# A change to a kernel

A Trainium2 kernel in raw Bass. Each change is traced through the code before it is run; then its result is given, and at the end why.

## The inputs

From the reference program:

~~~python
kernel_name = 'mk_prb_d1_jaxref_r2_cbaa89'
_drawn_inputs = setup_inputs
def setup_inputs(seed: int=0):
    np.random.seed(seed)
    _w = jnp.asarray
    def _L0_attn_setup():
        import jax, jax.numpy as jnp
        import numpy as np
        import math
        D_MODEL = 512
        NUM_HEADS = 16
        D_HEAD = D_MODEL // NUM_HEADS
        N_FREQ = D_HEAD // 2 + 1
        COMPRESSION_RATIO = 0.5
        def _spectral_filter(t, mask):
            tf = jnp.fft.rfft(t, axis=-1)
            tf = tf * mask
            return jnp.fft.irfft(tf, n=t.shape[-1], axis=-1).astype(t.dtype)
        key = jax.random.key(seed)
        k_x, k_qkv, k_out, k_b, k_m = jax.random.split(key, 5)
        B, S = (2, 1024)
        x = jax.random.normal(k_x, (B, S, D_MODEL), dtype=jnp.float32)
        w_qkv = jax.random.normal(k_qkv, (D_MODEL, 3 * D_MODEL), dtype=jnp.float32) / math.sqrt(D_MODEL)
        w_out = jax.random.normal(k_out, (D_MODEL, D_MODEL), dtype=jnp.float32) / math.sqrt(D_MODEL)
        b_out = jax.random.normal(k_b, (D_MODEL,), dtype=jnp.float32) * 0.01
        init_logit = math.log(COMPRESSION_RATIO / (1.0 - COMPRESSION_RATIO))
        mask_logits = init_logit + 0.1 * jax.random.normal(k_m, (N_FREQ,), dtype=jnp.float32)
        return {'x': x, 'w_qkv': w_qkv, 'w_out': w_out, 'b_out': b_out, 'mask_logits': mask_logits}
    _L0_attn_in = _L0_attn_setup()
    def _L0_ffn_setup():
        import jax, jax.numpy as jnp
        import numpy as np
        EXPERT_NUM = 8
        CAPACITY = 100
        key = jax.random.key(seed)
        k1, k2, k3 = jax.random.split(key, 3)
        B, S, H, E = (8, 1024, 512, EXPERT_NUM)
        x = jax.random.normal(k1, (B, S, H), dtype=jnp.float32)
        w_gate = jax.random.normal(k2, (H, E), dtype=jnp.float32) * 0.02
        w_expert = jax.random.normal(k3, (H, H), dtype=jnp.float32) * 0.02
        b_expert = jnp.zeros((H,), dtype=jnp.float32)
        return {'x': x, 'w_gate': w_gate, 'w_expert': w_expert, 'b_expert': b_expert}
    _L0_ffn_in = _L0_ffn_setup()
    _d = {'L0_attn_x': _L0_attn_in['x'], 'L0_attn_w_qkv': _L0_attn_in['w_qkv'], 'L0_attn_w_out': _L0_attn_in['w_out'], 'L0_attn_b_out': _L0_attn_in['b_out'], 'L0_attn_mask_logits': _L0_attn_in['mask_logits'], 'L0_ffn_w_gate': _L0_ffn_in['w_gate'], 'L0_ffn_w_expert': _L0_ffn_in['w_expert'], 'L0_ffn_b_expert': _L0_ffn_in['b_expert']}
    _x0 = _d['L0_attn_x']
    _d['L0_attn_x'] = jax.random.normal(jax.random.fold_in(jax.random.key(seed), 1), (4, 2048, 512), dtype=_x0.dtype)
    del _x0
    return _d
def setup_inputs(seed=0):
    import zlib
    import numpy as np
    out = dict(_drawn_inputs(seed))
    spreads = {'L0_ffn_b_expert': (0.0, 0.8)}
    factors = {'L0_attn_b_out': 6.026, 'L0_attn_mask_logits': 49.429, 'L0_ffn_w_gate': 6.028}
    for name, (base, spread) in spreads.items():
        noise = np.random.default_rng([zlib.crc32(name.encode()), seed]).standard_normal(out[name].shape)
        drawn = base * np.exp(spread * noise) if base else spread * noise
        out[name] = jnp.asarray(drawn.astype(out[name].dtype))
    for name, factor in factors.items():
        out[name] = (out[name] * factor).astype(out[name].dtype)
    return out
~~~

## The kernel

This version passes the check below. Parts that the changes do not touch are left out, as marked.

~~~python
from contextlib import ExitStack
import concourse.bass as bass
from concourse import mybir
F32 = mybir.dt.float32
F16 = mybir.dt.float16
BF16 = mybir.dt.bfloat16
ALU = mybir.AluOpType
ACT = mybir.ActivationFunctionType
AX = mybir.AxisListType
P = 128
CH = 512
EXPERTS = 8
CAPACITY = 100
EPS = 1e-5
XSCALE = 2.0 ** 10
WTOP = 2.0 ** 14
VSCALE = 2.0 ** 5
MSCALE = 256.0
def attention_and_experts_kernel(nc, x, w_qkv, w_out, b_out, mask_logits, w_gate, w_expert, b_expert,
                                 ident_c, basis_c, prefix_c, rank_c, token_c, place_c, out):
    B, S, D = x.shape
    DH = 32
    NF = mask_logits.shape[0]
    HQ = P // DH
    QUADS = D // P
    KB = D // P
    TT = CH // P
    CPB = S // CH
    NCH = B * CPB
    QB = B * QUADS
    NT = B * S // P
    STEPS = S // P
    UNITS = QB * CPB
    SCALE = float(DH) ** -0.5
# ... lines 35 to 37 left out
    qk_dram = nc.dram_tensor("qk_scratch", (QB, 2, CPB, 2, P, CH), F16).ap()
    v_dram = nc.dram_tensor("v_scratch", (QB, CPB, P, TT, P), F32).ap()
    base_dram = nc.dram_tensor("base_scratch", (B * S, D), F32).ap()
    inv_dram = nc.dram_tensor("inverse_scratch", (UNITS, HQ, CH), F32).ap()
    a_dram = nc.dram_tensor("attn_scratch", (UNITS, P, CH), F32).ap()
    with ExitStack() as whole:
        def keep(name, shape, dt):
            return whole.enter_context(nc.sbuf_tensor(name, shape, dt))
# ... lines 46 to 56 left out
        with ExitStack() as attention:
            k_max = attention.enter_context(nc.sbuf_tensor("k_max", [3 * DH, HQ, CPB, CH], F16))
            q_max = attention.enter_context(nc.sbuf_tensor("q_max", [3 * DH, 2, HQ, CH], F16))
            part = attention.enter_context(nc.sbuf_tensor("part", [P, 2, HQ * TT * CPB // 2], F32))
            mx = [attention.enter_context(nc.psum_tensor(f"mx{i}", [P, 2 * CH], F32)) for i in range(2)]
# ... lines 62 to 64 left out
def project(nc, g):
    D, DH, NF, HQ, QUADS, KB, TT, CPB, NCH = (g[k] for k in ("D", "DH", "NF", "HQ", "QUADS", "KB", "TT", "CPB", "NCH"))
    B = g["B"]
    ident, logits = g["ident"], g["logits"]
    MB = 2 * D // P
    QK_RING, V_RING, MM_RING = 4, 2, 4
    PRODUCTS = [(0, 0), (0, 1), (1, 0)]
    GROUPS = MB + TT
    with ExitStack() as ctx:
        def sb(name, shape, dt):
            return ctx.enter_context(nc.sbuf_tensor(name, shape, dt))
        def pb(name, shape, dt):
            return ctx.enter_context(nc.psum_tensor(name, shape, dt))
        def sem(name):
            return ctx.enter_context(nc.semaphore(name))
# ... lines 80 to 151 left out
        PAIRS = NCH // 2
# ... lines 153 to 157 left out
        WEIGHT_LOADS = 3
        with nc.Block() as block:
            @block.gpsimd
            def _(pool):
                x_view = g["x_rows"].rearrange("(i u t p) d -> i u p t d", u=2, t=TT, p=P)
                nc.gpsimd.dma_start(xs[:, 0, :, :], x_view[0, 0]).then_inc(x_in[0], 16)
                for n, (a, b) in enumerate(((0, 2), (2, 4))):
                    pool.wait_ge(w_maxed, n + 1)
                    nc.gpsimd.partition_all_reduce(w_top[:, a:b], w_max[:, a:b], P, bass.bass_isa.ReduceOp.max).then_inc(w_topped, 1)
                    if n == 0:
                        nc.gpsimd.dma_start(xs[:, 1, :, :], x_view[0, 1]).then_inc(x_in[1], 16)
                with pool.Fori(1, PAIRS) as i:
                    for u in range(2):
                        pool.wait_ge(x_turned, i * 2 + (u + 1))
                        nc.gpsimd.dma_start(xs[:, u, :, :], x_view[i, u]).then_inc(x_in[u], 16)
            @block.sync
            def _(sp):
                sp.dma_start(ident[:, :], g["ident_c"]).then_inc(ident_in, 16)
                sp.dma_start(w_qkv_sb[:, :, :], g["w_qkv"].rearrange("(j p) n -> p j n", p=P)).then_inc(weights_in, 16)
                sp.dma_start(basis[:, :], g["basis_c"]).then_inc(weights_in, 16)
                sp.wait_ge(zeroed, 1)
                sp.dma_start(w_gate_sb[:, :, 0:EXPERTS], g["w_gate"].rearrange("(j p) n -> p j n", p=P)).then_inc(weights_in, 16)
                for dst, src in ((g["b_out_sb"][:, :], g["b_out"].partition_broadcast(P)), (g["prefix"][:, :], g["prefix_c"]),
                                 (g["rank"][:, :], g["rank_c"]), (g["token_part"][:, :, :], g["token_c"]), (g["place"][:, :], g["place_c"])):
                    sp.dma_start(dst, src).then_inc(consts_in, 16)
                sp.wait_ge(consts_in, 5 * 16)
                for s in (*qk_stored, *v_stored):
                    sp.sem_inc(s, 16)
                x_view, base_view = (t.rearrange("(b c r) d -> b c r d", b=B, c=CPB) for t in (g["x_rows"], g["base_dram"]))
                with sp.Fori(0, B) as b:
                    with sp.Fori(0, CPB // 2) as ci:
                        for u in range(2):
                            c = b * CPB + ci * 2 + u
                            ch = ci * 2 + u
                            for m in range(MB):
                                sp.wait_ge(lo_ready, c * MB + (m + 1))
                                dst = g["qk_dram"].rearrange("(b q) k c l p t -> b q k c p l t", b=B)[b, m % QUADS, m // QUADS, ch]
                                sp.dma_start(dst, qk_out[:, m % QK_RING, :, :]).then_inc(qk_stored[m % QK_RING], 16)
                            sp.dma_start(base_view[b, ch], x_view[b, ch]).then_inc(copied, 16)
                            for t in range(TT):
                                sp.wait_ge(v_ready, c * TT + (t + 1 + TT))
                                dst = g["v_dram"].rearrange("(b q) c p t n -> b c t p q n", b=B)[b, ch, t]
                                sp.dma_start(dst, v_out[:, t % V_RING, :].rearrange("p (q n) -> p q n", q=QUADS)).then_inc(v_stored[t % V_RING], 16)
                for s in qk_stored:
                    sp.wait_ge(s, 16 * (1 + NCH * MB // QK_RING))
                for s in v_stored:
                    sp.wait_ge(s, 16 * (1 + NCH * TT // V_RING))
                sp.wait_ge(copied, 16 * NCH)
            @block.scalar
            def _(act):
                act.sem_inc(lg_ready, 1)
                ml = g["mask_logits"].rearrange("(f o) -> f o", o=1)
                for h in range(HQ):
                    act.dma_start(mask[h * DH:h * DH + NF, 0:1], ml).then_inc(mask_in, 16)
                    act.dma_start(mask[h * DH + NF:(h + 1) * DH, 0:1], ml[1:NF - 1, :]).then_inc(mask_in, 16)
                act.wait_ge(eps_set, 1)
                act.sem_inc(v_ready, TT)
                def high_half(halves, w, n):
                    nc.scalar.activation(halves[:, 0], w, ACT.Copy, scale=w_scale[:, n:n + 1]).then_inc(w_split, 1)
                def deviation(c):
                    act.wait_ge(aggregated, c + 1)
                    nc.scalar.activation(std[:, :], mean_var[:, :, 1], ACT.Sqrt, bias=eps[:, 0:1], scale=XSCALE ** -2).then_inc(std_ready, 1)
                def turned(c, u):
                    for j in range(KB):
                        act.wait_ge(xt_made, c * KB + (j + 1))
                        nc.scalar.activation(xt[:, u, 0, j, :], xt_ps[j % 2][:, :], ACT.Copy).then_inc(xt_high, 1)
                def chunk(c, u, more):
                    act.wait_ge(lg_made, c + 1)
                    act.wait_ge(lt_made, c + 1)
                    nc.scalar.activation(lg_sb[:, :], lg_ps[:, :], ACT.Copy, scale=w_inv[:, 1:2]).then_inc(lg_ready, 1)
                    for m in range(MB):
                        act.wait_ge(mm_done, c * GROUPS + (m + 1))
                        act.wait_ge(qk_stored[m % QK_RING], (c * (MB // QK_RING) + (m // QK_RING + 1)) * 16)
                        nc.scalar.activation(qk_out[:, m % QK_RING, 0, :], mm[m % MM_RING][:, :], ACT.Copy,
                                             scale=w_inv[:, 2 + m // QUADS:3 + m // QUADS]).then_inc(hi_ready, 1)
                        if m == 5 and more:
                            deviation(c + 1)
                    if more:
                        turned(c + 1, 1 - u)
                    for t in range(TT):
                        act.wait_ge(mm_done, c * GROUPS + (MB + t + 1))
                        act.wait_ge(v_stored[t % V_RING], (c * (TT // V_RING) + (t // V_RING + 1)) * 16)
                        nc.scalar.activation(v_out[:, t % V_RING, :], mm[(MB + t) % MM_RING][:, :], ACT.Copy, scale=VSCALE / (WTOP * XSCALE)).then_inc(v_ready, 1)
                deviation(0)
                turned(0, 0)
                act.wait_ge(mask_in, 2 * HQ * 16)
                nc.scalar.activation(mask[:, 1:2], mask[:, 0:1], ACT.Exp, scale=-1.0).then_inc(mask_exp, 1)
                for m in range(MB):
                    act.wait_ge(wf_made, m + 1)
                    nc.scalar.activation(w_filt[:, :, m * P:(m + 1) * P],
                                         mm[m % 2][:, :].rearrange("p (j n) -> p j n", j=KB), ACT.Copy).then_inc(wf_ready, 1)
                    if m == 2:
                        act.wait_ge(scaled, 1)
                        high_half(v_w, w_qkv_sb[:, :, 2 * D:3 * D], 0)
                        high_half(gate_w, w_gate_sb[:, :, :], 1)
                act.wait_ge(scaled, 2)
                for n in range(2):
                    high_half(qk_w[:, :, :, n * D:(n + 1) * D], w_filt[:, :, n * D:(n + 1) * D], 2 + n)
                act.wait_ge(ratio_ready, 1)
                nc.scalar.activation(balance[:, 1:2], balance[:, 0:1], ACT.Sqrt).then_inc(root_ready, 1)
                act.wait_ge(w_balanced, 1)
                with act.Fori(0, PAIRS - 1) as i:
                    chunk(i * 2, 0, True)
                    chunk(i * 2 + 1, 1, True)
                chunk(NCH - 2, 0, True)
                chunk(NCH - 1, 1, False)
# ... lines 264 to 269 left out
                def low_halves(c, u):
                    for j in range(KB):
                        dve.wait_ge(xt_high, c * KB + (j + 1))
                        nc.vector.tensor_tensor(xt[:, u, 1, j, :], xt_ps[j % 2][:, :], xt[:, u, 0, j, :], ALU.subtract).then_inc(xt_ready, 1)
# ... lines 274 to 308 left out
                def after(ins):
                    steps[0] += 1
                    ins.then_inc(dve_step, 1)
                    dve.wait_ge(dve_step, steps[0])
                def largest(n, w):
                    return nc.vector.tensor_reduce(out=w_max[:, n:n + 1], in_=w, op=ALU.max, axis=AX.XY, apply_absolute_value=True)
# ... lines 315 to 322 left out
                def low_half(halves, w, n):
                    dve.wait_ge(w_split, n + 1)
                    return nc.vector.scalar_tensor_tensor(out=halves[:, 1], in0=w, scalar=w_scale[:, n:n + 1], in1=halves[:, 0],
                                                          op0=ALU.mult, op1=ALU.subtract)
# ... lines 327 to 423 left out
                def turn_weights(m):
                    if m >= 2:
                        pe.wait_ge(wt_ready, m - 1)
                    for j in range(KB):
                        last = nc.tensor.transpose(xt_ps[m % 2][:, j * P:(j + 1) * P], w_qkv_sb[:, j, m * P:(m + 1) * P], ident[:, :])
                    last.then_inc(wt_made, 1)
# ... lines 430 to 448 left out
def route(nc, g):
    NT, KB, D = g["NT"], g["KB"], g["D"]
    N_TOKENS = NT * P
    logits, ident, prefix, rank, token_part, place = (g[k] for k in ("logits", "ident", "prefix", "rank", "token_part", "place"))
    GATE_PARTS = 3
    GROUPS = g["HQ"] * g["TT"] * g["CPB"] // 2
    PER_EXPERT = GROUPS // EXPERTS
    FIELDS = 2 + GATE_PARTS
    with ExitStack() as ctx:
        def sb(name, shape, dt):
            return ctx.enter_context(nc.sbuf_tensor(name, shape, dt))
        def pb(name, shape, dt):
            return ctx.enter_context(nc.psum_tensor(name, shape, dt))
        def sem(name):
            return ctx.enter_context(nc.semaphore(name))
# ... lines 464 to 533 left out
        def wide(a):
            return a.unsqueeze(2).to_broadcast(shape)
        with nc.Block() as block:
            @block.sync
            def _(sp):
                sp.dma_start(w_out_sb[:, :, :], g["w_out"].rearrange("(j p) n -> p j n", p=P)).then_inc(w_out_in, 16)
                sp.dma_start(w_exp_sb[:, :, :], g["w_expert"].rearrange("(j p) n -> p j n", p=P)).then_inc(w_exp_in, 16)
                sp.dma_start(b_exp_sb[:, :], g["b_expert"].partition_broadcast(P)).then_inc(w_exp_in, 16)
                load_queries(sp, g, g["q_max"][:, 0, :, :], 0, 0, queries_in)
                for h in range(g["HQ"]):
                    load_head_for_maxima(sp, g, 0, h, keys_in)
                sp.wait_ge(w_out_in, 16)
                sp.wait_ge(w_exp_in, 32)
            @block.gpsimd
            def _(pool):
                nc.gpsimd.memset(x_slot[:, :, :], 0.0).then_inc(cleared, 1)
                pool.wait_ge(cleared, 1)
                pool.wait_ge(w_maxed, 1)
                nc.gpsimd.partition_all_reduce(w_top[:, :], w_max[:, :], P, bass.bass_isa.ReduceOp.max).then_inc(w_topped, 1)
                pool.wait_ge(indexed, 1)
                for e in range(EXPERTS):
                    pool.indirect_dma_start(x_slot[:, e, :], None, g["x_rows"], bass.IndirectOffsetOnAxis(index[:, e:e + 1], 0),
                                            bounds_check=N_TOKENS - 1, oob_is_err=False).then_inc(gathered[e], 16)
                for e in range(EXPERTS):
                    pool.wait_ge(weighed, e + 1)
                    pool.indirect_dma_start(g["base_dram"], bass.IndirectOffsetOnAxis(index[:, e:e + 1], 0), o_slot[:, e % 2, :], None,
                                            bounds_check=N_TOKENS - 1, oob_is_err=False).then_inc(scattered[e % 2], 16)
                for s in scattered:
                    pool.wait_ge(s, 16 * EXPERTS // 2)
            @block.scalar
            def _(act):
                act.wait_ge(shifted, 1)
                nc.scalar.activation(probs[:, :, :], work[:, :, :], ACT.Exp).then_inc(exp_ready, 1)
                act.wait_ge(aggregated, 1)
                nc.scalar.activation(std[:, :], mean_var[:, :, 1], ACT.Sqrt, bias=eps[0:CAPACITY, 0:1]).then_inc(std_ready, 1)
                for e in range(EXPERTS):
                    act.wait_ge(turned, e + 1)
                    if e >= 2:
                        act.wait_ge(product, e - 1)
                    nc.scalar.activation(xt_slot[:, e % 2, :, :],
                                         turn_ps[e % 2][:, 0:KB * CAPACITY].rearrange("p (j n) -> p j n", j=KB), ACT.Copy).then_inc(turned_sb, 1)
            @block.tensor
            def _(pe):
                pe.wait_ge(chosen, 1)
                rhs = onehot16[:, :, :].rearrange("p t e -> p (t e)")
                nc.tensor.matmul(here_ps[:, :], prefix16[:, :], rhs, start=True, stop=True)
                nc.tensor.matmul(all_ps[:, :], all16[:, :], rhs, start=True, stop=True).then_inc(counted, 1)
                pe.wait_ge(listed, 1)
                for t in range(NT):
                    last = nc.tensor.matmul(slot_ps[0:CAPACITY, 0:FIELDS * EXPERTS], at_place[:, t, :],
                                            to_slot[:, t, :, :].rearrange("p k e -> p (k e)"), start=(t == 0), stop=(t == NT - 1))
                last.then_inc(queued, 1)
                def turn(e):
                    pe.wait_ge(normalised, e + 1)
                    if e >= 2:
                        pe.wait_ge(turned_sb, e - 1)
                    for j in range(KB):
                        last = nc.tensor.transpose(turn_ps[e % 2][:, j * CAPACITY:(j + 1) * CAPACITY], xn_slot[:, e, j * P:(j + 1) * P],
                                                   ident[0:CAPACITY, 0:CAPACITY])
                    last.then_inc(turned, 1)
                pe.wait_ge(w_exp_in, 32)
                pe.wait_ge(queries_in, 3 * 16)
                pe.wait_ge(keys_in, g["HQ"] * 3 * 16)
                turn(0)
                for e in range(EXPERTS):
                    if e + 1 < EXPERTS:
                        turn(e + 1)
                    pe.wait_ge(turned_sb, e + 1)
                    if e >= 2:
                        pe.wait_ge(weighed, e - 1)
                    for j in range(KB):
                        last = nc.tensor.matmul(prod_ps[e % 2][0:CAPACITY, :], xt_slot[:, e % 2, j, :], w_exp_sb[:, j, :],
                                                start=(j == 0), stop=(j == KB - 1))
                        if j == KB - 1:
                            last.then_inc(product, 1)
                        for n in range(e * PER_EXPERT + j * PER_EXPERT // KB, e * PER_EXPERT + (j + 1) * PER_EXPERT // KB):
                            if n >= 2:
                                pe.wait_ge(first_max_read, n - 1)
                            scores_for_maxima(nc, g, g["mx"][n % 2], 0, n).then_inc(first_max_done, 1)
            @block.vector
            def _(dve):
                steps = [0]
                def after(ins):
                    steps[0] += 1
                    ins.then_inc(dve_step, 1)
                    dve.wait_ge(dve_step, steps[0])
                V = nc.vector
# ... lines 621 to 691 left out
                after(last)
                for e in range(EXPERTS):
                    last = V.bn_aggr(mean_var[:, e, :], stats[:, e, :])
                last.then_inc(aggregated, 1)
                dve.wait_ge(std_ready, 1)
                after(V.reciprocal(rstd[:, :], std[:, :]))
                for e in range(EXPERTS):
                    V.tensor_scalar(xn_slot[:, e, :], x_slot[:, e, :], mean_var[:, e, 0:1], rstd[:, e:e + 1],
                                    ALU.subtract, ALU.mult).then_inc(normalised, 1)
                for e in range(EXPERTS):
                    for n in range(e * PER_EXPERT, (e + 1) * PER_EXPERT):
                        dve.wait_ge(first_max_done, n + 1)
                        V.reduce_max(g["part"][:, 0, n:n + 1], g["mx"][n % 2][:, :], AX.X).then_inc(first_max_read, 1)
                        if n == e * PER_EXPERT and e:
                            finish(e - 1)
                finish(EXPERTS - 1)
def load_halves(sp, dst, src, order, loaded):
    rows = dst.shape[0] // len(order)
    for r, half in enumerate(order):
        sp.dma_start(dst[r * rows:(r + 1) * rows], src[half]).then_inc(loaded, 16)
def load_head_for_maxima(sp, g, qb, h, loaded):
    src = g["qk_dram"][qb, 1].rearrange("c l (h d) t -> l h d c t", h=g["HQ"])
    load_halves(sp, g["k_max"][:, h, :, :], [src[0, h], src[1, h]], (0, 0, 1), loaded)
def load_queries(sp, g, dst, qb, c, loaded):
    src = g["qk_dram"][qb, 0, c].rearrange("l (h d) t -> l d h t", h=g["HQ"])
    load_halves(sp, dst, [src[0], src[1]], (0, 1, 0), loaded)
def scores_for_maxima(nc, g, bank, u, n):
    h, j, half = n // (2 * g["TT"]), n // 2 % g["TT"], n % 2
    for k in range(2):
        last = nc.tensor.matmul(bank[:, k * CH:(k + 1) * CH], g["q_max"][:, u, h, j * P:(j + 1) * P], g["k_max"][:, h, 2 * half + k, :],
                                start=True, stop=True)
    return last
def attend(nc, g):
    QB, CPB, STEPS, UNITS, HQ, DH, SCALE = (g[k] for k in ("QB", "CPB", "STEPS", "UNITS", "HQ", "DH", "SCALE"))
    ident = g["ident"]
    qk_dram, v_dram, a_dram, inv_dram = g["qk_dram"], g["v_dram"], g["a_dram"], g["inv_dram"]
    k_max, q_max, part, mx = g["k_max"], g["q_max"], g["part"], g["mx"]
    TT = CH // P
    QT = CH // P
    KROWS = 3 * DH
    XROWS = KROWS + 2
    RP = 8
    GR = HQ * QT * (CPB // 2)
    EXPS = HQ * STEPS
    ON_DVE = [5, 8, 11]
    ON_PE = ["sum", 14, 15]
    ON_POOL = [s for s in range(STEPS) if s not in ON_DVE + ON_PE]
    ADDS = len(ON_POOL) - 1
    DVE_ADDS_AT = [24, 26, 28, 30]
    INVERT_AT = 15
    DIVIDE_AT = 6
    READ_SUMS_AT = 10
    READ_DENOMINATORS_AT = 11
    ORDER = ("GGVSSGSSGSGSASSGGSSCSGSGSVSSGGSSVSSGGSSVSGSGSVSGSGSVSGSGSVSSGGSSVSSGGSSVGSSVSSG"
             "GSSVSSGGSSVSSVSSGGSSVSSGGSSVSSASSTASVS")
    assert [ORDER.count(k) for k in "SGVACT"] == [EXPS, GR, STEPS, len(ON_PE), 1, 1]
    FREE_GR, FREE_PV, FREE_EX = 2 * GR, STEPS, 2
    with ExitStack() as ctx:
        def sb(name, shape, dt):
            return ctx.enter_context(nc.sbuf_tensor(name, shape, dt))
        def pb(name, shape, dt):
            return ctx.enter_context(nc.psum_tensor(name, shape, dt))
        def sem(name):
            return ctx.enter_context(nc.semaphore(name))
        k_exp = sb("k_exp", [XROWS, CPB, HQ, CH], F16)
        q_exp = sb("q_exp", [XROWS, 2, HQ, CH], F16)
        v_sb = sb("v_sb", [P, CPB, TT, P], F32)
        probs = sb("probs", [P, RP, HQ, CH], F32)
        acc = sb("acc", [P, 2, HQ, CH], F32)
        dve_acc = sb("dve_acc", [P, HQ, CH], F32)
        ones = sb("ones", [P, DH], F32)
        row_max = sb("row_max", [P, GR // 2], F32)
        max_hi = sb("max_hi", [HQ * QT, 2, P], F16)
        max_lo = sb("max_lo", [HQ * QT, 2, P], F16)
        o_sb = sb("o_sb", [P, 2, CH], F32)
        d_sb = sb("d_sb", [P, 2, CH], F32)
        d_dense = sb("d_dense", [P, HQ * CH // P], F32)
        inv_dense = sb("inv_dense", [P, HQ * CH // P], F32)
        inv_sb = sb("inv_sb", [P, 2, CH], F32)
        a_sb = sb("a_sb", [P, 2, CH], F32)
        ex = [pb(f"ex{i}", [P, CH], F32) for i in range(2)]
        o_ps = pb("o_ps", [P, CH], F32)
        d_ps = pb("d_ps", [P, CH], F32)
        ones_set = sem("ones_set")
        kmax_in = [sem(f"kmax_in{h}") for h in range(HQ)]
        qmax_in = [sem(f"qmax_in{u}") for u in range(2)]
        qexp_in = [sem(f"qexp_in{u}") for u in range(2)]
        kv_in = [sem(f"kv_in{h}") for h in range(2)]
        rows_in = [sem(f"rows_in{u}") for u in range(2)]
        stored = [sem(f"stored{u}") for u in range(2)]
        mx_done = sem("mx_done")
        mx_read = sem("mx_read")
        row_ready = sem("row_ready")
        row_turned = sem("row_turned")
        hi_made = sem("hi_made")
        lo_made = sem("lo_made")
        ex_done = sem("ex_done")
        p_ready = sem("p_ready")
        pv_done = sem("pv_done")
        on_pe = sem("on_pe")
        on_dve = sem("on_dve")
        dense_in = sem("dense_in")
        inv_stored = sem("inv_stored")
        inv_in = sem("inv_in")
        on_pool = sem("on_pool")
        d_done = sem("d_done")
        o_read = sem("o_read")
        d_read = sem("d_read")
        inverted = sem("inverted")
        divided = sem("divided")
        with nc.Block() as block:
            @block.sync
            def _(sp):
                def load_kmax(qb, h):
                    load_head_for_maxima(sp, g, qb, h, kmax_in[h])
                def load_qmax(qb, c):
                    load_queries(sp, g, q_max[:, c % 2, :, :], qb, c, qmax_in[c % 2])
                def load_qexp(qb, c):
                    load_queries(sp, g, q_exp[0:KROWS, c % 2, :, :], qb, c, qexp_in[c % 2])
                def load_kv(qb, half):
                    for c in (2 * half, 2 * half + 1):
                        src = qk_dram[qb, 1, c].rearrange("l (h d) t -> l d h t", h=HQ)
                        load_halves(sp, k_exp[0:KROWS, c, :, :], [src[0], src[1]], (0, 0, 1), kv_in[half])
                        sp.dma_start(v_sb[:, c, :, :], v_dram[qb, c]).then_inc(kv_in[half], 16)
                def rows(qb, c):
                    v = qb * CPB + c
                    sp.wait_ge(lo_made, v + 1)
                    for r, src in ((KROWS, max_hi), (KROWS + 1, max_lo)):
                        dst = q_exp[r:r + 1, c % 2, :, :].rearrange("o h (j q) -> o (h j) q", q=P)
                        sp.dma_start(dst, src[:, c % 2, :]).then_inc(rows_in[c % 2], 16)
                def store(v, u):
                    sp.wait_ge(divided, v + 3)
                    sp.dma_start(a_dram[v], a_sb[:, u, :]).then_inc(stored[u], 16)
                def denominators(v, u):
                    sp.wait_ge(d_read, v + 2)
                    for h in range(HQ):
                        sp.dma_start(d_dense[h * DH:(h + 1) * DH, :], d_sb[h * DH:h * DH + 1, u, :].rearrange("o (r n) -> o r n", r=DH)).then_inc(dense_in, 16)
                    sp.wait_ge(inverted, v + 3)
                    sp.dma_start(inv_dram[v].rearrange("h (r n) -> (h r) n", r=DH), inv_dense[:, :]).then_inc(inv_stored, 16)
                    sp.wait_ge(inv_stored, v * 16 + 16)
                    for h in range(HQ):
                        sp.dma_start(inv_sb[h * DH:(h + 1) * DH, u, :], inv_dram[v, h].partition_broadcast(DH)).then_inc(inv_in, 16)
                def quad(qb, before, more):
                    for c in range(CPB):
                        v = qb * CPB + c
                        sp.wait_ge(o_read, v + 1)
                        load_qexp(qb, c)
                        if c >= 2 or before:
                            denominators(v - 2, c % 2)
                        if c + 1 < CPB or more:
                            sp.wait_ge(mx_read, v * GR + (FREE_GR))
                            if c + 1 < CPB:
                                load_qmax(qb, c + 1)
                            else:
                                load_qmax(qb + 1, 0)
                                for h in range(HQ):
                                    sp.wait_ge(mx_read, v * GR + (FREE_GR + (h + 1) * GR // HQ))
                                    load_kmax(qb + 1, h)
                        if c == 0:
                            sp.wait_ge(pv_done, v * STEPS + (FREE_PV - STEPS // 2))
                            load_kv(qb, 0)
                        rows(qb, c)
                        if c == 0:
                            sp.wait_ge(o_read, v + 2)
                            load_kv(qb, 1)
                        if c >= 2 or before:
                            store(v - 2, c % 2)
                for s in stored:
                    sp.sem_inc(s, 16)
                for s in (*kmax_in, qmax_in[0]):
                    sp.sem_inc(s, 3 * 16)
                quad(0, False, True)
                with sp.Fori(1, QB - 1) as qb:
                    quad(qb, True, True)
                quad(QB - 1, True, False)
                denominators(UNITS - 2, 0)
                denominators(UNITS - 1, 1)
                store(UNITS - 2, 0)
                store(UNITS - 1, 1)
                for s in stored:
                    sp.wait_ge(s, 16 * (1 + UNITS // 2))
            @block.vector
            def _(dve):
                dve.sem_inc(mx_read, FREE_GR + GR)
                dve.sem_inc(inverted, 2)
                dve.sem_inc(on_dve, len(DVE_ADDS_AT))
                nc.vector.memset(ones[:, :], 1.0)
                nc.vector.memset(k_exp[KROWS:XROWS, :, :, :], MSCALE).then_inc(ones_set, 1)
                def invert(v):
                    dve.wait_ge(dense_in, v * (HQ * 16) + HQ * 16)
                    nc.vector.reciprocal(inv_dense[:, :], d_dense[:, :]).then_inc(inverted, 1)
                def add(v, u, piece):
                    k, heads = piece // 2 + 1, slice(piece % 2 * 2, piece % 2 * 2 + 2)
                    s = ON_DVE[k]
                    dve.wait_ge(p_ready, v * EXPS + (FREE_EX + HQ * s + heads.stop))
                    if piece == 0:
                        dve.wait_ge(on_pe, v * len(ON_PE) + 1)
                    if k > 1:
                        dve.wait_ge(on_dve, v * len(DVE_ADDS_AT) + (len(DVE_ADDS_AT) + piece - 1))
                    a = dve_acc[:, heads, :] if k > 1 else probs[:, (u * STEPS + ON_DVE[0]) % RP, heads, :]
                    nc.vector.tensor_tensor(dve_acc[:, heads, :], a, probs[:, (u * STEPS + s) % RP, heads, :], ALU.add).then_inc(on_dve, 1)
                def maxima(v, u, before, grouped=True):
                    for n in range(GR if grouped else 0):
                        if n == INVERT_AT and before:
                            invert(v - 2)
                        if n in DVE_ADDS_AT:
                            add(v - 1, 1 - u, DVE_ADDS_AT.index(n))
                        dve.wait_ge(mx_done, v * GR + (n + 1))
                        nc.vector.reduce_max(part[:, u, n:n + 1], mx[(u * (GR + 1) + n) % 2][:, :], AX.X).then_inc(mx_read, 1)
                    dve.wait_ge(mx_read, v * GR + (GR + FREE_GR))
                    nc.vector.tensor_tensor(row_max[:, :], part[:, u, 0:GR:2], part[:, u, 1:GR:2], ALU.max).then_inc(row_ready, 1)
                    turned = mx[(u * (GR + 1) + GR) % 2][0:HQ * QT, 0:P]
                    dve.wait_ge(row_turned, v + 1)
                    nc.vector.tensor_scalar(max_hi[:, u, :], turned, -1.0 / MSCALE, None, ALU.mult).then_inc(hi_made, 1)
                    dve.wait_ge(hi_made, v + 1)
                    nc.vector.scalar_tensor_tensor(out=max_lo[:, u, :], in0=turned, scalar=-1.0 / MSCALE, in1=max_hi[:, u, :],
                                                   op0=ALU.mult, op1=ALU.subtract).then_inc(lo_made, 1)
                maxima(0, 0, False, grouped=False)
                maxima(1, 1, False)
                with dve.Fori(1, UNITS // 2) as i:
                    maxima(i * 2, 0, True)
                    maxima(i * 2 + 1, 1, True)
                invert(UNITS - 2)
                for piece in range(len(DVE_ADDS_AT)):
                    add(UNITS - 1, 1, piece)
                invert(UNITS - 1)
            @block.gpsimd
            def _(pool):
                pool.sem_inc(on_pool, ADDS)
                pool.sem_inc(divided, 2)
                def divide(v, v2, u):
                    pool.wait_ge(o_read, v + 3)
                    pool.wait_ge(inv_in, v * (HQ * 16) + HQ * 16)
                    pool.wait_ge(stored[u], v2 * 16 + 16)
                    nc.gpsimd.tensor_tensor(a_sb[:, u, :], o_sb[:, u, :], inv_sb[:, u, :], ALU.mult).then_inc(divided, 1)
                def unit(v, v2, u, before):
                    pool.wait_ge(d_done, v + 1)
                    for n, s in enumerate(ON_POOL[1:]):
                        pool.wait_ge(p_ready, v * EXPS + (FREE_EX + HQ * (s + 1)))
                        a = probs[:, ON_POOL[0] + u * STEPS % RP, :, :] if n == 0 else acc[:, u, :, :]
                        if n:
                            pool.wait_ge(on_pool, v * ADDS + (ADDS + n))
                        nc.gpsimd.tensor_tensor(acc[:, u, :, :], a, probs[:, (u * STEPS + s) % RP, :, :], ALU.add).then_inc(on_pool, 1)
                        if n == DIVIDE_AT and before:
                            divide(v - 1, v2 - (1 - u), 1 - u)
                unit(0, 0, 0, False)
                unit(1, 0, 1, True)
                with pool.Fori(1, UNITS // 2) as i:
                    unit(i * 2, i, 0, True)
                    unit(i * 2 + 1, i, 1, True)
                divide(UNITS - 1, UNITS // 2 - 1, 1)
            @block.scalar
            def _(act):
                act.sem_inc(p_ready, FREE_EX)
                act.sem_inc(o_read, 2)
                act.sem_inc(d_read, 1)
                def read_o(v, u):
                    act.wait_ge(pv_done, v * STEPS + (FREE_PV + STEPS))
                    act.wait_ge(divided, v + 1)
                    nc.scalar.activation(o_sb[:, u, :], o_ps[:, :], ACT.Copy).then_inc(o_read, 1)
                def read_d(v, u):
                    act.wait_ge(d_done, v + 3)
                    act.wait_ge(inverted, v + 1)
                    nc.scalar.activation(d_sb[:, u, :], d_ps[:, :], ACT.Copy).then_inc(d_read, 1)
                def unit(v, u, before):
                    for s in range(STEPS):
                        for h in range(HQ):
                            n = HQ * s + h
                            if n == READ_SUMS_AT and before:
                                read_o(v - 1, 1 - u)
                            if n == READ_DENOMINATORS_AT and before:
                                read_d(v - 1, 1 - u)
                            if h == 0:
                                old = s - RP
                                act.wait_ge(pv_done, v * STEPS + (FREE_PV + old + 1))
                                back, at = (1, old + STEPS) if old < 0 else (0, old)
                                if at in ON_DVE:
                                    act.wait_ge(on_dve, v * len(DVE_ADDS_AT) + (len(DVE_ADDS_AT) * (1 - back) + 2 * max(ON_DVE.index(at), 1)))
                                elif at in ON_PE:
                                    act.wait_ge(on_pe, v * len(ON_PE) + (len(ON_PE) * (1 - back) + ON_PE.index(at) + 1))
                                else:
                                    act.wait_ge(on_pool, v * ADDS + (ADDS * (1 - back) + max(ON_POOL.index(at), 1)))
                            act.wait_ge(ex_done, v * EXPS + (n + 1))
                            nc.scalar.activation(probs[:, (u * STEPS + s) % RP, h, :], ex[n % 2][:, :], ACT.Exp, scale=SCALE).then_inc(p_ready, 1)
                unit(0, 0, False)
                unit(1, 1, True)
                with act.Fori(1, UNITS // 2) as i:
                    unit(i * 2, 0, True)
                    unit(i * 2 + 1, 1, True)
                read_o(UNITS - 1, 1)
                read_d(UNITS - 1, 1)
            @block.tensor
            def _(pe):
                pe.sem_inc(pv_done, FREE_PV)
                pe.sem_inc(mx_done, GR)
                pe.sem_inc(on_pe, len(ON_PE))
                pe.sem_inc(d_done, 2)
                pe.wait_ge(ones_set, 1)
                def max_group(v, v2, v4, u, n):
                    if n == 0:
                        pe.wait_ge(qmax_in[u], (v2 + 1) * (3 * 16))
                    if n % (2 * QT) == 0:
                        pe.wait_ge(kmax_in[n // (2 * QT)], (v4 + 1) * (3 * 16))
                    if n != 1:
                        pe.wait_ge(mx_read, v * GR + (FREE_GR + n - 1 if n else FREE_GR))
                    else:
                        pe.wait_ge(lo_made, v)
                    scores_for_maxima(nc, g, mx[(u * (GR + 1) + n) % 2], u, n).then_inc(mx_done, 1)
                def turn_rows(v, u):
                    pe.wait_ge(row_ready, v + 1)
                    bank = mx[(u * (GR + 1) + GR) % 2]
                    nc.tensor.transpose(bank[0:HQ * QT, 0:P], row_max[:, :], ident[:, :]).then_inc(row_turned, 1)
                def scores(v, u, s, h):
                    n = HQ * s + h
                    pe.wait_ge(p_ready, v * EXPS + (n + 1))
                    nc.tensor.matmul(ex[n % 2][:, :], k_exp[:, s // TT, h, s % TT * P:(s % TT + 1) * P], q_exp[:, u, h, :],
                                     start=True, stop=True).then_inc(ex_done, 1)
                def sums(v, u, s):
                    pe.wait_ge(p_ready, v * EXPS + (FREE_EX + HQ * (s + 1)))
                    if s == 0:
                        pe.wait_ge(o_read, v + 2)
                    for h in range(HQ):
                        last = nc.tensor.matmul(o_ps[h * DH:(h + 1) * DH, :], v_sb[:, s // TT, s % TT, h * DH:(h + 1) * DH],
                                                probs[:, (u * STEPS + s) % RP, h, :], start=(s == 0), stop=(s == STEPS - 1))
                    last.then_inc(pv_done, 1)
                def add_up(v, u, s):
                    if s == ON_PE[0]:
                        pe.wait_ge(d_read, v + 1)
                    if s == "sum":
                        pe.wait_ge(on_dve, v * len(DVE_ADDS_AT) + 2 * len(DVE_ADDS_AT))
                    else:
                        pe.wait_ge(p_ready, v * EXPS + (FREE_EX + HQ * (s + 1)))
                    weights = dve_acc if s == "sum" else probs[:, (u * STEPS + s) % RP, :, :]
                    for h in range(HQ):
                        last = nc.tensor.matmul(d_ps[h * DH:(h + 1) * DH, :], ones[:, :], weights[:, h, :],
                                                start=(s == ON_PE[0]), stop=False)
                    last.then_inc(on_pe, 1)
                def close(v, u):
                    pe.wait_ge(on_pool, v * ADDS + 2 * ADDS)
                    for h in range(HQ):
                        last = nc.tensor.matmul(d_ps[h * DH:(h + 1) * DH, :], ones[:, :], acc[:, u, h, :], start=False, stop=True)
                    last.then_inc(d_done, 1)
                def unit(v, v2, v4, w2, w4, u, before, after):
                    n_scores = n_groups = n_sums = n_adds = 0
                    for work in ORDER:
                        if work == "S":
                            s, h = divmod(n_scores, HQ)
                            if n_scores == 0:
                                pe.wait_ge(qexp_in[u], (v2 + 1) * (3 * 16))
                                pe.wait_ge(rows_in[u], (v2 + 1) * (2 * 16))
                            if n_scores % (EXPS // 2) == 0:
                                pe.wait_ge(kv_in[s // (STEPS // 2)], (v4 + 1) * (8 * 16))
                            scores(v, u, s, h)
                            n_scores += 1
                        elif work == "G":
                            if after:
                                max_group(v + 1, w2, w4, 1 - u, n_groups)
                            n_groups += 1
                        elif work == "V":
                            if n_sums:
                                sums(v, u, n_sums - 1)
                            elif before:
                                sums(v - 1, 1 - u, STEPS - 1)
                            n_sums += 1
                        elif work == "A":
                            if n_adds:
                                add_up(v, u, ON_PE[n_adds - 1])
                            elif before:
                                add_up(v - 1, 1 - u, ON_PE[-1])
                            n_adds += 1
                        elif work == "C" and before:
                            close(v - 1, 1 - u)
                        elif work == "T" and after:
                            turn_rows(v + 1, 1 - u)
                def pair(i, before=True, after=True):
                    v = i * 2
                    unit(v, i, v // CPB, i, (v + 1) // CPB, 0, before, True)
                    unit(v + 1, i, (v + 1) // CPB, i + 1, (v + 2) // CPB, 1, True, after)
                turn_rows(0, 0)
                pair(0, before=False)
                with pe.Fori(1, UNITS // 2 - 1) as i:
                    pair(i)
                pair(UNITS // 2 - 1, after=False)
                sums(UNITS - 1, 1, STEPS - 1)
                add_up(UNITS - 1, 1, ON_PE[-1])
                close(UNITS - 1, 1)
def finish_rows(nc, g):
    B, CPB, QUADS, D, NCH = (g[k] for k in ("B", "CPB", "QUADS", "D", "NCH"))
    TT = CH // P
    PAIRS = NCH // 2
    PRODUCTS = [(0, 0), (0, 1), (1, 0)]
    out_w, b_out_sb, out_scale = g["out_w"], g["b_out_sb"], g["out_scale"]
    with ExitStack() as ctx:
        def sb(name, shape, dt):
            return ctx.enter_context(nc.sbuf_tensor(name, shape, dt))
        def sem(name):
            return ctx.enter_context(nc.semaphore(name))
        a_in = sb("a_in", [P, 2, QUADS, CH], F32)
        a_halves = sb("a_halves", [P, 2, 2, QUADS, CH], F16)
        base_in = sb("base_in", [P, 2, TT, D], F32)
        o_out = sb("o_out", [P, 2, TT, D], F32)
        prod = [ctx.enter_context(nc.psum_tensor(f"prod{t}", [P, D], F32)) for t in range(TT)]
        a_loaded = [sem(f"a_loaded{u}") for u in range(2)]
        base_loaded = [sem(f"base_loaded{u}") for u in range(2)]
        out_stored = [sem(f"out_stored{u}") for u in range(2)]
        a_high = sem("a_high")
        a_split = sem("a_split")
        biased = sem("biased")
        multiplied = sem("multiplied")
        summed = sem("summed")
        with nc.Block() as block:
            @block.sync
            def _(sp):
                for s in out_stored:
                    sp.sem_inc(s, 16)
                a_view = g["a_dram"].rearrange("(b q c) p t -> b c p q t", b=B, q=QUADS)
                base_view = g["base_dram"].rearrange("(b c t p) d -> b c p t d", b=B, c=CPB, t=TT)
                with sp.Fori(0, B) as b:
                    with sp.Fori(0, CPB // 2) as ci:
                        for u in range(2):
                            c = b * CPB + ci * 2 + u
                            ch = ci * 2 + u
                            sp.wait_ge(a_split, c + 1)
                            sp.dma_start(a_in[:, u, :, :], a_view[b, ch]).then_inc(a_loaded[u], 16)
                            sp.wait_ge(summed, c * TT + TT)
                            sp.dma_start(base_in[:, u, :, :], base_view[b, ch]).then_inc(base_loaded[u], 16)
            @block.scalar
            def _(act):
                view = g["out_rows"].rearrange("(i u t p) d -> i u p t d", u=2, t=TT, p=P)
                def high(c, c2, u):
                    act.wait_ge(a_loaded[u], (c2 + 1) * 16)
                    act.wait_ge(multiplied, c * TT + TT)
                    nc.scalar.activation(a_halves[:, u, 0, :, :], a_in[:, u, :, :], ACT.Copy).then_inc(a_high, 1)
                def store(c, c2, u):
                    act.wait_ge(summed, c * TT + 3 * TT)
                    act.dma_start(view[c2, u], o_out[:, u, :, :]).then_inc(out_stored[u], 16)
                high(0, 0, 0)
                with act.Fori(0, PAIRS - 1) as i:
                    high(i * 2 + 1, i, 1)
                    store(i * 2, i, 0)
                    high(i * 2 + 2, i + 1, 0)
                    store(i * 2 + 1, i, 1)
                high(NCH - 1, PAIRS - 1, 1)
                store(NCH - 2, PAIRS - 1, 0)
                store(NCH - 1, PAIRS - 1, 1)
                for s in out_stored:
                    act.wait_ge(s, 16 * (1 + NCH // 2))
            @block.gpsimd
            def _(pool):
                with pool.Fori(0, PAIRS) as i:
                    for u in range(2):
                        pool.wait_ge(base_loaded[u], i * 16 + 16)
                        nc.gpsimd.tensor_tensor(base_in[:, u, :, :], base_in[:, u, :, :],
                                                b_out_sb[:, :].unsqueeze(1).to_broadcast([P, TT, D]), ALU.add).then_inc(biased, 1)
            @block.tensor
            def _(pe):
                pe.sem_inc(multiplied, 2 * TT)
                with pe.Fori(0, PAIRS) as i:
                    for u in range(2):
                        pe.wait_ge(a_split, i * 2 + (u + 3))
                        for t in range(TT):
                            pe.wait_ge(summed, (i * 2 + u) * TT + (t + 1 + TT))
                            for q in range(QUADS):
                                for a, b in PRODUCTS:
                                    last = nc.tensor.matmul(prod[t][:, :], a_halves[:, u, a, q, t * P:(t + 1) * P], out_w[:, b, q, :],
                                                            start=(q == a == b == 0), stop=(q == QUADS - 1 and a == 1))
                            last.then_inc(multiplied, 1)
            @block.vector
            def _(dve):
                dve.sem_inc(summed, 2 * TT)
                dve.sem_inc(a_split, 2)
                def low(c, u):
                    dve.wait_ge(a_high, c + 1)
                    nc.vector.tensor_tensor(a_halves[:, u, 1, :, :], a_in[:, u, :, :], a_halves[:, u, 0, :, :], ALU.subtract).then_inc(a_split, 1)
                def chunk(c, c2, u, more):
                    dve.wait_ge(biased, c + 1)
                    dve.wait_ge(out_stored[u], c2 * 16 + 16)
                    for t in range(TT):
                        if t == 1 and more:
                            low(c + 1, 1 - u)
                        dve.wait_ge(multiplied, c * TT + (t + 1 + 2 * TT))
                        nc.vector.scalar_tensor_tensor(out=o_out[:, u, t, :], in0=prod[t][:, :], scalar=out_scale[:, 0:1],
                                                       in1=base_in[:, u, t, :], op0=ALU.mult, op1=ALU.add).then_inc(summed, 1)
                low(0, 0)
                with dve.Fori(0, PAIRS - 1) as i:
                    chunk(i * 2, i, 0, True)
                    chunk(i * 2 + 1, i, 1, True)
                chunk(NCH - 2, PAIRS - 1, 0, True)
                chunk(NCH - 1, PAIRS - 1, 1, False)
_INS = ["L0_attn_x", "L0_attn_w_qkv", "L0_attn_w_out", "L0_attn_b_out", "L0_attn_mask_logits",
        "L0_ffn_w_gate", "L0_ffn_w_expert", "L0_ffn_b_expert"]
def _constants(tokens):
    import numpy as np
    dh, heads = 32, 4
    n = np.arange(dh)
    rows = [np.sqrt((1.0 if f in (0, dh // 2) else 2.0) / dh) * np.cos(2 * np.pi * f * n / dh) for f in range(dh // 2 + 1)]
    rows += [np.sqrt(2.0 / dh) * np.sin(2 * np.pi * f * n / dh) for f in range(1, dh // 2)]
    basis = np.kron(np.eye(heads), np.stack(rows)).astype(np.float32)
    prefix = np.triu(np.ones((P, P))).astype(np.float32)
    rank = np.tile(np.arange(EXPERTS, 0, -1), (P, 1)).astype(np.float32)
    token = np.zeros((P, 2, tokens // P), np.float32)
    token[:, 0] = np.arange(tokens // P) * P
    token[:, 1] = np.arange(1, P + 1)[:, None]
    place = np.tile(np.arange(1, CAPACITY + 1), (P, 1)).astype(np.float32)
    return {"ident": np.eye(P, dtype=np.float32), "basis": basis, "prefix": prefix, "rank": rank,
            "token": token, "place": place}
def kernel(**inputs):
    import numpy as np
    import concourse.bacc as bacc
    from concourse.bass_utils import run_bass_kernel_spmd
    nc = bacc.Bacc("TRN2", target_bir_lowering=False, num_devices=1)
    arrays, args = {}, []
    for name, a in [(n, inputs[n]) for n in _INS] + list(_constants(inputs["L0_attn_x"].shape[0] * inputs["L0_attn_x"].shape[1]).items()):
        a = np.ascontiguousarray(a)
        arrays[f"in_{name}"] = a
        args.append(nc.dram_tensor(f"in_{name}", a.shape, mybir.dt.from_np(a.dtype), kind="ExternalInput").ap())
    out = nc.dram_tensor("out_0", inputs["L0_attn_x"].shape, F32, kind="ExternalOutput").ap()
    attention_and_experts_kernel(nc, *args, out)
    r = run_bass_kernel_spmd(nc, [arrays], core_ids=[0])
    return r.results[0]["out_0"]
~~~

## The check

Each version is built for the chip and then run in the instruction-level simulator with its race detector on. The run must end, and the outputs must be finite and agree with the reference within bounds. A version can fail by a data race, a semaphore race, a deadlock, NaN or inf, wrong values, a read of memory that it has not written, or a refusal by the build. The simulator fills memory that was never written with NaN and refuses most reads of bytes that still belong to an earlier tile. The race detector takes semaphore waits and drains, with what follows from them, as order. Queue order serves between TensorE's matmuls and transposes, except in the row-tile case below; on another engine it does not order a compute instruction's write after an earlier compute instruction's read, whatever the distance. It also counts as data races, when nothing orders them, two engines on one PSUM bank and 32-partition quadrant, reads included; two matmuls from different row tiles of one tiling mode into one bank and quadrant; and two Pool instructions in which different Q7 cores both read or both write the same 16 partitions, the cores being counted from each operand's start partition. A wait on an engine's compute instruction covers its earlier compute instructions. Most reads of SBUF or PSUM bytes last written under another tensor's name are refused, padding included.

## Change 1, to the kernel above

~~~diff
--- before.py
+++ after.py
@@ -875,8 +875,6 @@
                 dve.sem_inc(mx_read, FREE_GR + GR)
                 dve.sem_inc(inverted, 2)
                 dve.sem_inc(on_dve, len(DVE_ADDS_AT))
-                nc.vector.memset(ones[:, :], 1.0)
-                nc.vector.memset(k_exp[KROWS:XROWS, :, :, :], MSCALE).then_inc(ones_set, 1)
                 def invert(v):
                     dve.wait_ge(dense_in, v * (HQ * 16) + HQ * 16)
                     nc.vector.reciprocal(inv_dense[:, :], d_dense[:, :]).then_inc(inverted, 1)
@@ -907,6 +905,8 @@
                     nc.vector.scalar_tensor_tensor(out=max_lo[:, u, :], in0=turned, scalar=-1.0 / MSCALE, in1=max_hi[:, u, :],
                                                    op0=ALU.mult, op1=ALU.subtract).then_inc(lo_made, 1)
                 maxima(0, 0, False, grouped=False)
+                nc.vector.memset(ones[:, :], 1.0)
+                nc.vector.memset(k_exp[KROWS:XROWS, CPB // 2:, :, :], MSCALE).then_inc(ones_set, 1)
                 maxima(1, 1, False)
                 with dve.Fori(1, UNITS // 2) as i:
                     maxima(i * 2, 0, True)
@@ -918,6 +918,7 @@
             @block.gpsimd
             def _(pool):
                 pool.sem_inc(on_pool, ADDS)
+                nc.gpsimd.memset(k_exp[KROWS:XROWS, 0:CPB // 2, :, :], MSCALE).then_inc(ones_set, 1)
                 pool.sem_inc(divided, 2)
                 def divide(v, v2, u):
                     pool.wait_ge(o_read, v + 3)
@@ -986,7 +987,6 @@
                 pe.sem_inc(mx_done, GR)
                 pe.sem_inc(on_pe, len(ON_PE))
                 pe.sem_inc(d_done, 2)
-                pe.wait_ge(ones_set, 1)
                 def max_group(v, v2, v4, u, n):
                     if n == 0:
                         pe.wait_ge(qmax_in[u], (v2 + 1) * (3 * 16))
@@ -1068,6 +1068,7 @@
                     unit(v, i, v // CPB, i, (v + 1) // CPB, 0, before, True)
                     unit(v + 1, i, (v + 1) // CPB, i + 1, (v + 2) // CPB, 1, True, after)
                 turn_rows(0, 0)
+                pe.wait_ge(ones_set, 2)
                 pair(0, before=False)
                 with pe.Fori(1, UNITS // 2 - 1) as i:
                     pair(i)
~~~

### Trace

1. The hunks, in order.
 - DVE, hunk 1: the memsets of `ones` and `k_exp[KROWS:XROWS]` leave the head of the queue, with the `ones_set` increment.
 - DVE, hunk 2: after `maxima(0, 0, ...)` come the memset of `ones` and one of `k_exp[KROWS:XROWS, CPB // 2:]`, which increments `ones_set`.
 - Pool, hunk 3: a memset of `k_exp[KROWS:XROWS, 0:CPB // 2]`, also incrementing `ones_set`, between two `sem_inc`.
 - PE, hunk 4: `pe.wait_ge(ones_set, 1)` goes.
 - PE, hunk 5: `pe.wait_ge(ones_set, 2)` appears after `turn_rows(0, 0)`.

2. Coverage. x is (4, 2048, 512), so CPB = 4, QB = 16, UNITS = 64, GR = 4·4·2 = 32. KROWS = 96 and XROWS = 98. Pool writes chunks 0 and 1, DVE chunks 2 and 3, each 2·4·512·2 = 8192 bytes on partitions 96 and 97. The union is the old region, with no overlap. The `load_kv` DMAs write rows 0:96 only. Every byte has a writer under the name `k_exp`.

3. Legality. Both memsets write float16 SBUF, starting at partition 96, with 256.0, which float16 holds exactly. Pool touches no PSUM here. No space changes.

4. Can the wait for 2 be met by the wrong increments? `ones_set` gets exactly one increment from DVE and one from Pool, and nothing else printed touches it. A value of 2 needs both, whichever comes first. The DVE increment sits on the second memset, and a wait on it covers the earlier memset of `ones`. No subset satisfies the wait.

5. Does the move make a cycle? DVE's `maxima(0, 0)` waits `mx_read` for 0 + 32 + 64 = 96, which `dve.sem_inc(mx_read, FREE_GR + GR)` supplies. It writes `row_max`, then waits `row_turned` for 1. PE reaches `turn_rows(0, 0)` before the new wait; it needs `row_ready` 1, already given. DVE continues through `max_hi` and `max_lo` to the memsets. Pool's memset has only a `sem_inc` before it. PE then gets 2. Had the wait stayed above `turn_rows`, DVE and PE would have blocked each other; it did not stay there.

6. What did the removed wait guard in `turn_rows(0, 0)`? That transpose reads `row_max`, ordered by `row_ready`, and `ident`, loaded in an earlier block. It writes `mx[32 % 2]`, that is `mx[0]`, last read by DVE's `reduce_max` in `route`; an earlier instruction of the same DVE queue than the one that increments `row_ready`, so this wait covers it.

7. Readers of the moved bytes. `scores` reads `k_exp[:, ...]` with all 98 rows; `add_up` and `close` read `ones`. All lie in `pair` or after it, behind the wait for 2. The first G group in `unit(0, ...)` uses `k_max` and `q_max`, not these. Later units never rewrite rows 96 and 97, so one wait suffices through the middle pairs and the last.

8. Pool against Pool: can core 0, counted from start partition 96, clash with core 6 of a later instruction starting at 0? The memset writes partitions 96 and 97 through core 0; `tensor_tensor` on `acc` writes 96–111 through core 6. The Trainium skill's GPSIMD page says successive Pool instructions do not synchronise the cores, so a semaphore path is needed. `pool.wait_ge(d_done, 1)` is no help: PE preloads 2.
 The next wait, for s = 1, is `p_ready` at 2 + 8 = 10, of which only 2 are preloaded. The other eight come from ACT's exponentials, each after `ex_done` from a PE `scores` issued after `ones_set` reached 2. The chain memset, `ones_set`, PE, `ex_done`, ACT, `p_ready`, Pool is complete, so the pair is ordered.

9. DVE neighbours. Before the memsets stands the write of `max_lo`; after them, `maxima(1, 1)` with reads of `mx` and writes of `part`. None shares bytes with `ones` or `k_exp`. Its first real wait, `mx_done` at 32 + 1, needs a PE group after the wait for 2, which the earlier memsets have already released. `pool.sem_inc(divided, 2)` after the memset delays nothing that the memset needs.

10. Reuse from the prior phase. `k_exp` may occupy bytes of `route` tensors, and Pool now writes there at its block start, as DVE did before. `route` closes its block with its scatters awaited by Pool and its loads by SP; the block boundary separates the rest.

11. Weighing. No fault survives. The riskiest new access is the Pool memset at partition 96 against the first `acc` addition; `pool.wait_ge(p_ready, v * EXPS + (FREE_EX + HQ * (s + 1)))`, fed through `pe.wait_ge(ones_set, 2)`, closes it. The forecast is a pass.

Verdict before the run: it passes the check (chance of passing: 93 in 100).

### Result

The version passed the check.

## Why change 1 passed

A near version failed with a data race:

~~~text
RaceCondition: Serialization hazard (Pool instruction with Q7 core 6 writing SBUF partitions 96-111 then Pool instruction with Q7 core 0 writing SBUF partitions 96-111): the earlier instruction is Pool instruction #42 and engine Pool is only synchronized with Pool instructions through #41 when the current instruction issues; two Q7 cores both reading, or both writing, the same 16 SBUF partitions at the same time can corrupt data and hang the Pool engine (seen on trn2 hardware). Make the Pool engine wait for the earlier instruction's completion before it issues the current one.
Earlier instruction:
[cut]
~~~

From that version to this one:

~~~diff
--- before.py
+++ after.py
@@ -906,4 +906,5 @@
                                                    op0=ALU.mult, op1=ALU.subtract).then_inc(lo_made, 1)
                 maxima(0, 0, False, grouped=False)
+                nc.vector.memset(ones[:, :], 1.0)
                 nc.vector.memset(k_exp[KROWS:XROWS, CPB // 2:, :, :], MSCALE).then_inc(ones_set, 1)
                 maxima(1, 1, False)
@@ -918,5 +919,4 @@
             def _(pool):
                 pool.sem_inc(on_pool, ADDS)
-                nc.gpsimd.memset(ones[:, :], 1.0)
                 nc.gpsimd.memset(k_exp[KROWS:XROWS, 0:CPB // 2, :, :], MSCALE).then_inc(ones_set, 1)
                 pool.sem_inc(divided, 2)
~~~

The place where it could most easily have broken is the Pool queue. The memset of `k_exp[KROWS:XROWS, 0:CPB // 2, :, :]` starts at partition 96, so core 0 writes partitions 96 and 97. A Pool instruction that writes all 128 partitions from 0 has core 6 write 96–111. Two such instructions need a semaphore path or an explicit drain between them.

In the near version `nc.gpsimd.memset(ones[:, :], 1.0)` stood directly before it. `ones` spans all 128 partitions from 0, so core 6 wrote 96–111; nothing made Pool wait before core 0 wrote there. The message names exactly that: core 6, then core 0, the earlier instruction not covered. In the passing version that memset is on DVE, and the `k_exp` memset is the only Pool compute instruction of this block before the additions.

The later additions start at partition 0, but `pool.wait_ge(p_ready, v * EXPS + (FREE_EX + HQ * (s + 1)))` asks for 10 at s = 1, with 2 preloaded. The other eight come from exponentials that follow PE scores, which follow `pe.wait_ge(ones_set, 2)`; that value needs the Pool memset complete. The rule comes from the message and the check's statement; the Trainium skill's GPSIMD page supports it, saying consecutive Pool instructions are no barrier between cores.

On a chip. No chip run of this version is shown, and a pass in the simulator leaves that open.

The trace in hindsight. The forecast was right. Step 8 decided it: it counted cores from the start partition, found core 0 against core 6, dismissed the `d_done` wait because PE preloads 2, and followed `p_ready` 10 back to `ones_set`. Steps 4, 5 and 7 supply the links that chain needs.

Step 10 rested partly on left-out allocation and on the block boundary; the pass settles that doubt for the checker only. Step 10 was also loose in saying that SP awaits the loads of `route`: SP awaits `w_out_in` and `w_exp_in`, while the query and key loads are awaited by PE, and the block boundary carries the step all the same. For step 6, the DMA that loads `ident` is printed in `project`, but no printed line waits on `ident_in`.

To carry over. When a memset starting at a partition other than 0 moves to Pool, count the Q7 cores from its start partition and look for a semaphore path or an explicit drain between it and the Pool instructions before and after it that reach the same 16 partitions through another core.
